# Weight preparation in the prologue: projection splits moved from GpSimd to ScalarE and VectorE, FFN bias loaded with each expert chunk, one shared wait before the staging memory is reused

A Trainium2 kernel in raw Bass, reviewed for correctness before it was run.

## The reference

~~~python
import numpy as np
import jax
import jax.numpy as jnp
def _softmax(x, axis=-1):
    return jax.nn.softmax(x, axis=axis)
def _gelu(x):
    return jax.nn.gelu(x, approximate=True)
def _silu(x):
    return jax.nn.silu(x)
def _sigmoid(x):
    return jax.nn.sigmoid(x)
def _layernorm(x, axis=-1, eps=1e-05):
    m = jnp.mean(x, axis=axis, keepdims=True)
    v = jnp.var(x, axis=axis, keepdims=True)
    return (x - m) / jnp.sqrt(v + eps)
def _scatter_add(tgt, idx, src, axis=0):
    return tgt.at[idx].add(src)
def _segment_sum(src, seg, n):
    return jax.ops.segment_sum(src, seg, n)
kernel_name = 'mk_audio_tower_d1_tok_audfeat768_r4_6ced37'
def setup_inputs(seed: int=0):
    np.random.seed(seed)
    _w = jnp.asarray
    def _rec_inputs():
        import jax
        import jax.numpy as jnp
        _rk = jax.random.key(seed)
        x = -0.000392918 + 0.999932 * jax.random.normal(jax.random.fold_in(_rk, 1), (64, 256, 128), jnp.float32)
        return x
    x = _rec_inputs()
    def _L0_tok_setup():
        import jax, jax.numpy as jnp
        import numpy as np
        PATCH_LEN = 16
        STRIDE = 8
        EPS = 1e-05
        key = jax.random.key(seed)
        k1, k2, k3 = jax.random.split(key, 3)
        B, S, F = (32, 1024, 128)
        d_model = 192
        patch_dim = PATCH_LEN * F
        x = jax.random.normal(k1, (B, S, F), dtype=jnp.float32)
        W = jax.random.normal(k2, (d_model, patch_dim), dtype=jnp.float32) * (1.0 / np.sqrt(patch_dim))
        b = jax.random.normal(k3, (d_model,), dtype=jnp.float32) * 0.01
        gamma = jnp.ones((d_model,), dtype=jnp.float32)
        beta = jnp.zeros((d_model,), dtype=jnpp.float32) if False else jnp.zeros((d_model,), dtype=jnp.float32)
        return {'x': x, 'W': W, 'b': b, 'gamma': gamma, 'beta': beta}
    _L0_tok_all = _L0_tok_setup()
    _L0_tok_in = {k: v for k, v in _L0_tok_all.items() if k in ('W', 'b', 'gamma', 'beta')}
    del _L0_tok_all
    def _L0_attn_setup():
        import jax, jax.numpy as jnp
        import numpy as np
        D_MODEL = 192
        D_STATE = 64
        D_CONV = 4
        EXPAND = 2
        HEADDIM = 64
        D_INNER = EXPAND * D_MODEL
        NHEADS = D_INNER // HEADDIM
        CONV_DIM = D_INNER + 2 * D_STATE
        D_IN_PROJ = 2 * D_INNER + 2 * D_STATE + NHEADS
        BATCH, SEQLEN = (2, 256)
        EPS = 1e-05
        def _forward(x, ln_w, ln_b, W_in, conv_w, conv_b, dt_bias, A_log, D, rms_w, W_out):
            b, l, _ = x.shape
            mu = jnp.mean(x, -1, keepdims=True)
            var = jnp.mean((x - mu) ** 2, -1, keepdims=True)
            xn = (x - mu) * jax.lax.rsqrt(var + EPS) * ln_w + ln_b
            zxbcdt = xn @ W_in
            z = zxbcdt[..., :D_INNER]
            xBC = zxbcdt[..., D_INNER:D_INNER + CONV_DIM]
            dt_raw = zxbcdt[..., -NHEADS:]
            xp = jnp.pad(xBC, ((0, 0), (D_CONV - 1, 0), (0, 0)))
            xBC = sum((xp[:, k:k + l, :] * conv_w[:, k] for k in range(D_CONV))) + conv_b
            xBC = jax.nn.silu(xBC)
            xh = xBC[..., :D_INNER].reshape(b, l, NHEADS, HEADDIM)
            Bm = xBC[..., D_INNER:D_INNER + D_STATE]
            Cm = xBC[..., D_INNER + D_STATE:]
            dt = jax.nn.softplus(dt_raw + dt_bias)
            A = -jnp.exp(A_log)
            decay = jnp.exp(dt * A)
            def step(h, inp):
                dec_t, dt_t, x_t, B_t, C_t = inp
                h = h * dec_t[..., None, None] + (dt_t[..., None] * x_t)[..., None] * B_t[:, None, None, :]
                y = jnp.einsum('bhpn,bn->bhp', h, C_t)
                return (h, y)
            h0 = jnp.zeros((b, NHEADS, HEADDIM, D_STATE), x.dtype)
            seq = (decay.transpose(1, 0, 2), dt.transpose(1, 0, 2), xh.transpose(1, 0, 2, 3), Bm.transpose(1, 0, 2), Cm.transpose(1, 0, 2))
            _, ys = jax.lax.scan(step, h0, seq)
            y = ys.transpose(1, 0, 2, 3) + D[None, None, :, None] * xh
            y = y.reshape(b, l, D_INNER)
            g = y * jax.nn.silu(z)
            g = g * jax.lax.rsqrt(jnp.mean(g * g, -1, keepdims=True) + EPS) * rms_w
            return g @ W_out + x
        key = jax.random.key(seed)
        ks = jax.random.split(key, 8)
        n = lambda i, shape, s: jax.random.normal(ks[i], shape, jnp.float32) * s
        return {'x': n(0, (BATCH, SEQLEN, D_MODEL), 1.0), 'ln_w': jnp.ones((D_MODEL,), jnp.float32), 'ln_b': jnp.zeros((D_MODEL,), jnp.float32), 'W_in': n(1, (D_MODEL, D_IN_PROJ), 0.02), 'conv_w': n(2, (CONV_DIM, D_CONV), 0.2), 'conv_b': jnp.zeros((CONV_DIM,), jnp.float32), 'dt_bias': n(3, (NHEADS,), 0.5), 'A_log': jnp.log(jnp.linspace(1.0, 16.0, NHEADS, dtype=jnp.float32)), 'D': jnp.ones((NHEADS,), jnp.float32), 'rms_w': jnp.ones((D_INNER,), jnp.float32), 'W_out': n(4, (D_INNER, D_MODEL), 0.02)}
    _L0_attn_all = _L0_attn_setup()
    _L0_attn_in = {k: v for k, v in _L0_attn_all.items() if k in ('ln_w', 'ln_b', 'W_in', 'conv_w', 'conv_b', 'dt_bias', 'A_log', 'D', 'rms_w', 'W_out')}
    del _L0_attn_all
    def _L0_ffn_setup():
        import jax, jax.numpy as jnp
        import numpy as np
        B, T, H, F, E = (128, 32, 192, 768, 3)
        key = jax.random.key(seed)
        ks = jax.random.split(key, 4)
        s = 0.02
        return {'x': jax.random.normal(ks[0], (B, T, H), jnp.float32), 'Wg': jax.random.normal(ks[1], (E, H), jnp.float32) * s, 'W1': jax.random.normal(ks[2], (E, H, F), jnp.float32) * s, 'b1': jnp.zeros((E, F), jnp.float32), 'W2': jax.random.normal(ks[3], (E, F, H), jnp.float32) * s, 'b2': jnp.zeros((E, H), jnp.float32)}
    _L0_ffn_all = _L0_ffn_setup()
    _L0_ffn_in = {k: v for k, v in _L0_ffn_all.items() if k in ('Wg', 'W1', 'b1', 'W2', 'b2')}
    del _L0_ffn_all
    return {'x': x, 'L0_tok_W': _L0_tok_in['W'], 'L0_tok_b': _L0_tok_in['b'], 'L0_tok_gamma': _L0_tok_in['gamma'], 'L0_tok_beta': _L0_tok_in['beta'], 'L0_attn_ln_w': _L0_attn_in['ln_w'], 'L0_attn_ln_b': _L0_attn_in['ln_b'], 'L0_attn_W_in': _L0_attn_in['W_in'], 'L0_attn_conv_w': _L0_attn_in['conv_w'], 'L0_attn_conv_b': _L0_attn_in['conv_b'], 'L0_attn_dt_bias': _L0_attn_in['dt_bias'], 'L0_attn_A_log': _L0_attn_in['A_log'], 'L0_attn_D': _L0_attn_in['D'], 'L0_attn_rms_w': _L0_attn_in['rms_w'], 'L0_attn_W_out': _L0_attn_in['W_out'], 'L0_ffn_Wg': _L0_ffn_in['Wg'], 'L0_ffn_W1': _L0_ffn_in['W1'], 'L0_ffn_b1': _L0_ffn_in['b1'], 'L0_ffn_W2': _L0_ffn_in['W2'], 'L0_ffn_b2': _L0_ffn_in['b2']}
def reference(x, L0_tok_W, L0_tok_b, L0_tok_gamma, L0_tok_beta, L0_attn_ln_w, L0_attn_ln_b, L0_attn_W_in, L0_attn_conv_w, L0_attn_conv_b, L0_attn_dt_bias, L0_attn_A_log, L0_attn_D, L0_attn_rms_w, L0_attn_W_out, L0_ffn_Wg, L0_ffn_W1, L0_ffn_b1, L0_ffn_W2, L0_ffn_b2):
    import jax
    import jax.numpy as jnp
    def _L0_tok_ref(x, W, b, gamma, beta):
        import jax, jax.numpy as jnp
        import numpy as np
        PATCH_LEN = 16
        STRIDE = 8
        EPS = 1e-05
        B, S, F = x.shape
        n_patches = (S - PATCH_LEN) // STRIDE + 1
        idx = jnp.arange(n_patches)[:, None] * STRIDE + jnp.arange(PATCH_LEN)[None, :]
        patches = x[:, idx, :]
        patches = patches.transpose(0, 1, 3, 2).reshape(B, n_patches, F * PATCH_LEN)
        y = jnp.einsum('bnk,dk->bnd', patches, W) + b
        mu = jnp.mean(y, axis=-1, keepdims=True)
        var = jnp.mean(jnp.square(y - mu), axis=-1, keepdims=True)
        y = (y - mu) * jax.lax.rsqrt(var + EPS) * gamma + beta
        return y
    def _L0_attn_ref(x, ln_w, ln_b, W_in, conv_w, conv_b, dt_bias, A_log, D, rms_w, W_out):
        import jax, jax.numpy as jnp
        import numpy as np
        D_MODEL = 192
        D_STATE = 64
        D_CONV = 4
        EXPAND = 2
        HEADDIM = 64
        D_INNER = EXPAND * D_MODEL
        NHEADS = D_INNER // HEADDIM
        CONV_DIM = D_INNER + 2 * D_STATE
        D_IN_PROJ = 2 * D_INNER + 2 * D_STATE + NHEADS
        BATCH, SEQLEN = (2, 256)
        EPS = 1e-05
        def _forward(x, ln_w, ln_b, W_in, conv_w, conv_b, dt_bias, A_log, D, rms_w, W_out):
            b, l, _ = x.shape
            mu = jnp.mean(x, -1, keepdims=True)
            var = jnp.mean((x - mu) ** 2, -1, keepdims=True)
            xn = (x - mu) * jax.lax.rsqrt(var + EPS) * ln_w + ln_b
            zxbcdt = xn @ W_in
            z = zxbcdt[..., :D_INNER]
            xBC = zxbcdt[..., D_INNER:D_INNER + CONV_DIM]
            dt_raw = zxbcdt[..., -NHEADS:]
            xp = jnp.pad(xBC, ((0, 0), (D_CONV - 1, 0), (0, 0)))
            xBC = sum((xp[:, k:k + l, :] * conv_w[:, k] for k in range(D_CONV))) + conv_b
            xBC = jax.nn.silu(xBC)
            xh = xBC[..., :D_INNER].reshape(b, l, NHEADS, HEADDIM)
            Bm = xBC[..., D_INNER:D_INNER + D_STATE]
            Cm = xBC[..., D_INNER + D_STATE:]
            dt = jax.nn.softplus(dt_raw + dt_bias)
            A = -jnp.exp(A_log)
            decay = jnp.exp(dt * A)
            def step(h, inp):
                dec_t, dt_t, x_t, B_t, C_t = inp
                h = h * dec_t[..., None, None] + (dt_t[..., None] * x_t)[..., None] * B_t[:, None, None, :]
                y = jnp.einsum('bhpn,bn->bhp', h, C_t)
                return (h, y)
            h0 = jnp.zeros((b, NHEADS, HEADDIM, D_STATE), x.dtype)
            seq = (decay.transpose(1, 0, 2), dt.transpose(1, 0, 2), xh.transpose(1, 0, 2, 3), Bm.transpose(1, 0, 2), Cm.transpose(1, 0, 2))
            _, ys = jax.lax.scan(step, h0, seq)
            y = ys.transpose(1, 0, 2, 3) + D[None, None, :, None] * xh
            y = y.reshape(b, l, D_INNER)
            g = y * jax.nn.silu(z)
            g = g * jax.lax.rsqrt(jnp.mean(g * g, -1, keepdims=True) + EPS) * rms_w
            return g @ W_out + x
        return _forward(x, ln_w, ln_b, W_in, conv_w, conv_b, dt_bias, A_log, D, rms_w, W_out)
    def _L0_ffn_ref(x, Wg, W1, b1, W2, b2):
        import jax, jax.numpy as jnp
        import numpy as np
        B, T, H, F, E = (128, 32, 192, 768, 3)
        scores = jax.nn.softmax(jnp.mean(x, axis=1) @ Wg.T, axis=-1)
        _, idx = jax.lax.top_k(scores, 1)
        sel = idx[:, 0]
        h = jax.nn.gelu(jnp.einsum('bth,ehf->betf', x, W1) + b1[None, :, None, :], approximate=False)
        y = jnp.einsum('betf,efh->beth', h, W2) + b2[None, :, None, :]
        w = scores * jax.nn.one_hot(sel, E, dtype=scores.dtype)
        out = jnp.einsum('beth,be->bth', y, w)
        return out
    h = _L0_tok_ref(x, L0_tok_W, L0_tok_b, L0_tok_gamma, L0_tok_beta)
    h = h + _L0_attn_ref(_layernorm(h, axis=-1), L0_attn_ln_w, L0_attn_ln_b, L0_attn_W_in, L0_attn_conv_w, L0_attn_conv_b, L0_attn_dt_bias, L0_attn_A_log, L0_attn_D, L0_attn_rms_w, L0_attn_W_out)
    h = h + _L0_ffn_ref(_layernorm(h, axis=-1), L0_ffn_Wg, L0_ffn_W1, L0_ffn_b1, L0_ffn_W2, L0_ffn_b2)
    return h
_drawn_inputs = setup_inputs
def setup_inputs(seed=0):
    import zlib
    import numpy as np
    out = dict(_drawn_inputs(seed))
    spreads = {'L0_tok_gamma': (1.0, 0.2),
     'L0_tok_beta': (0.0, 0.1),
     'L0_attn_ln_w': (1.0, 0.2),
     'L0_attn_ln_b': (0.0, 0.329),
     'L0_attn_conv_b': (0.0, 0.1),
     'L0_attn_D': (1.0, 0.6),
     'L0_attn_rms_w': (1.0, 0.2),
     'L0_ffn_b1': (0.0, 0.8),
     'L0_ffn_b2': (0.0, 0.473)}
    factors = {'L0_tok_b': 5.425,
     'L0_attn_dt_bias': 33.25,
     'L0_attn_A_log': 64.0,
     'L0_ffn_Wg': 2.843,
     'L0_ffn_W1': 4.143,
     'L0_ffn_W2': 3.807}
    for name, (base, spread) in spreads.items():
        noise = np.random.default_rng([zlib.crc32(name.encode()), seed]).standard_normal(out[name].shape)
        drawn = base * np.exp(spread * noise) if base else spread * noise
        out[name] = jnp.asarray(drawn.astype(out[name].dtype))
    for name, factor in factors.items():
        out[name] = (out[name] * factor).astype(out[name].dtype)
    return out
~~~

## The kernel before

This version passed the check below.

Parts that the change does not touch are left out, as marked.

~~~python
from contextlib import ExitStack
import concourse.bass as bass
from concourse import mybir
F32 = mybir.dt.float32
F32R = mybir.dt.float32r
I32 = mybir.dt.int32
U32 = mybir.dt.uint32
ALU = mybir.AluOpType
ACT = mybir.ActivationFunctionType
AX = mybir.AxisListType
ds = bass.ds
EPS = 1e-5
LOG_MAX = 88.6
RATE_UNIT = 2.0 ** 64
DECAY_MAX = 1024.0
LOG1P_TERMS = [1 / 17, 1 / 15, 1 / 13, 1 / 11, 1 / 9, 1 / 7, 1 / 5, 1 / 3]
def need(eng, s, n):
    if isinstance(n, int) and n <= 0:
        return
    eng.wait_ge(s, n)
class Steps:
    def __init__(self, eng, s, per, index):
# ... lines 23 to 27 left out
    def settle(self):
        self.eng.wait_ge(self.s, self.base + self.n)
    def then(self, ins):
        self.did(ins)
        self.settle()
def audio_tower(nc, x, tok_W, tok_b, tok_gamma, tok_beta, ln_w, ln_b, W_in, conv_w, conv_b, dt_bias,
                A_log, D, rms_w, W_out, Wg, W1, b1, W2, b2, out):
    NSEQ, S, F = x.shape
    DM, KP = tok_W.shape
    PL = KP // F
    ST = PL // 2
    NP = (S - PL) // ST + 1
    BLK = S // ST
    SB = 128 // BLK
    T = SB * NP
    NG = NSEQ // (2 * SB)
    T2 = 2 * T
    DH = DM // 2
    DI = W_out.shape[0]
    NC = DI // 128
    H = D.shape[0]
    HD = DI // H
    NS = (conv_w.shape[0] - DI) // 2
    WI = W_in.shape[1]
    TAPS = conv_w.shape[1]
    NE, _, FF = W1.shape
    FC = FF // 128
    FH = FF // 2
    NTOK = NSEQ * NP
    NT = NSEQ // SB + NE - 1
    SLOTS = NT * SB
    ROW = DM + 2
    MISS = 4096
    CH = NC + 1
    NCH = CH + NC
    assert F == 128 and BLK * SB == 128 and 2 * NS == 128 and H == 2 * NC and HD == 64
    assert MISS > NTOK and NT % 2 == 0 and TAPS == 4
    hid = nc.dram_tensor("hid", (NTOK, ROW), F32, kind="Internal").ap()
    out_rows = out.rearrange("b n d -> (b n) d")
    ctx = ExitStack()
    with ctx:
        def sb(name, shape, dt=F32, stack=ctx):
            return stack.enter_context(nc.sbuf_tensor(name, shape, dt))
        def sem(name):
            return ctx.enter_context(nc.semaphore(name))
        bank = [ctx.enter_context(nc.psum_tensor(f"bank{i}", [128, 512], F32)) for i in range(8)]
# ... lines 74 to 85 left out
        WDT = sb("WDT", [DH, 2, H])
# ... lines 87 to 89 left out
        dtb = sb("dtb", [T, H])
        alog = sb("alog", [T, H])
        expa = sb("expa", [T, H])
        alogc = sb("alogc", [T, H])
        rate = sb("rate", [T, H])
        lnw = sb("lnw", [DH, 2])
        lnb = sb("lnb", [DH, 2])
        cw = sb("cw", [128, CH, TAPS])
        cb = sb("cb", [128, CH])
        Dc = sb("Dc", [128, NC])
        rmsw = sb("rmsw", [128, NC])
        WO = sb("WO", [128, NC, DM])
        WT = sb("WT", [128, PL, 2 * DM], F32R)
        WIh = sb("WIh", [DH, 2, WI], F32R)
        WIl = sb("WIl", [DH, 2, WI], F32R)
        W1h = sb("W1h", [DH + 1, NE * 2 * FF], F32R)
        W1l = sb("W1l", [DH + 1, NE * 2 * FF], F32R)
        W2s = sb("W2s", [128, NE * FC, 2 * DM], F32R)
        w1raw = sb("w1raw", [DH, FF])
        w2raw = sb("w2raw", [128, NE, DM])
        WgT = sb("WgT", [DH, 2, NE])
        b2c = sb("b2c", [T, NE * DM])
        skip = sb("skip", [T, 2 * NG, DM])
        means = sb("means", [DH, 2, NSEQ])
        tri = sb("tri", [NSEQ, NSEQ])
        k4 = sb("k4", [NSEQ, NSEQ // SB])
        iota_s = sb("iota_s", [NSEQ, SLOTS])
        iota_t = sb("iota_t", [T, NP])
        rowid = sb("rowid", [NSEQ, T])
        one = ExitStack()
        xraw = sb("xraw", [128, 2, ST * F], stack=one)
        xTh = sb("xTh", [128, 2, ST * 128], F32R, one)
        xTl = sb("xTl", [128, 2, ST * 128], F32R, one)
        raw = ExitStack()
        wtraw = sb("wtraw", [DH, 2, KP], stack=raw)
        wiraw = sb("wiraw", [DH, 2, WI], stack=raw)
        b1raw = sb("b1raw", [DH + 1, NE * FF], stack=raw)
        woraw = sb("woraw", [128, NC, DM], stack=raw)
        raw.close()
        emb = sb("emb", [T, 2, DM], stack=one)
        h0 = sb("h0", [T, 2, DM], stack=one)
        xc = sb("xc", [T, 2, DM], stack=one)
        an = sb("an", [T, 2, DM], stack=one)
        st0 = sb("st0", [T, 2, 6], stack=one)
        mv0 = sb("mv0", [T, 2, 2], stack=one)
        st1 = sb("st1", [T, 2, 6], stack=one)
# ... lines 136 to 142 left out
        acc = sb("acc", [128, CH, T2], stack=one)
        xs = sb("xs", [128, NC, T2], stack=one)
        zs = sb("zs", [128, NC, T2], stack=one)
        BC = sb("BC", [128, T2], stack=one)
        CT = sb("CT", [NS, T2], stack=one)
# ... lines 148 to 195 left out
        bT = (bank[0], bank[1])
        bE = bank[2]
        bX = bank[3]
        bP = (bank[4], bank[5])
        bY = (bank[6], bank[7])
        bIn = (bP[0], bP[1], bP[0], bP[1], bY[0], bY[1], bP[0])
        c_const = sem("c_const")
        c_wt = sem("c_wt")
        c_wi = sem("c_wi")
        c_b1 = sem("c_b1")
        c_x = [sem("c_x0"), sem("c_x1")]
        c_C = sem("c_C")
        c_w1 = sem("c_w1")
        c_w2 = sem("c_w2")
        c_hid = sem("c_hid")
        p_ident = sem("p_ident")
        p_mask = sem("p_mask")
        p_idle = sem("p_idle")
        p_wi = sem("p_wi")
        v_mask = sem("v_mask")
        a_expa = sem("a_expa")
        t_wt = sem("t_wt")
        a_wt = sem("a_wt")
        v_wt = sem("v_wt")
        v_alog = sem("v_alog")
        v_wo = sem("v_wo")
        t_x = sem("t_x")
        a_xh = sem("a_xh")
# ... lines 224 to 274 left out
        EMB, EMB_READ, EMB_STAT = 4, 2, 4
        VLN, VLN_H0, VLN_STAT, VLN_XC, VLN_AN = 5, 1, 3, 4, 5
        LNP, LNP_RS0, LNP_H0, LNP_RS1, LNP_SKIP = 8, 2, 4, 7, 8
        SP, SP_DT = 17, 15
        OV, OV_MS, OV_ROWS, OV_STAT = 10, 1, 8, 8
        PO, PO_RR, PO_R = 3, 1, 3
        CONSTS = 18
# ... lines 282 to 285 left out
        HT = FC // 2 * T
        R_SCORE, R_PICK, R_PLACE = 1, 2, 3
        VR_LOGIT = 3 + 3
        VR_CHOICE = VR_LOGIT + 4 + 2 * NE
        VR_PLACE = VR_CHOICE + NE + 7
        VR_TILE = VR_PLACE + NE
        VR_ALL = VR_TILE + 5
        def stage_one_done(eng):
            eng.wait_ge(c_hid, 32 * NG)
            eng.wait_ge(t_mean, NG)
            eng.wait_ge(v_mean, NG)
        def tiles(eng, at, first):
            for s in range(first, 4):
                at(s, s % 2)
# ... lines 300 to 310 left out
        def stage_two_pool(pool):
# ... lines 312 to 318 left out
            def at(s, par):
                if tile(s + 3):
                    i, p = s + 3, (par + 1) % 2
                    need(pool, v_b, left_by(i, 2))
                    gp.tensor_copy(idg[:, p:p + 1], idx[:, ds(i, 1)]).then_inc(p_id, 1)
                    pool.wait_ge(p_id, i + 1)
                    apart(pool)
# ... lines 326 to 329 left out
                if tile(s - 2):
                    i, p = s - 2, par
                    need(pool, c_s[p], 16 * turns(i, p))
                    gp.tensor_copy(ids[:, p:p + 1], idx[:, ds(i, 1)]).then_inc(p_is, 1)
                    pool.wait_ge(p_is, i + 1)
                    pool.wait_ge(v_fin, 3 * i + 3)
# ... lines 336 to 341 left out
        def stage_two_act(act):
# ... lines 343 to 347 left out
            def at(s, par):
# ... lines 349 to 353 left out
                if tile(s + 1):
                    i, p = s + 1, (par + 1) % 2
                    act.wait_ge(t_b, i + 1)
                    need(act, t_up, left_by(i, 2))
                    ac.activation(bTh[0:DH, p, :], eB[0:DH, 0:2 * T], ACT.Copy).then_inc(a_b, 1)
                if tile(s):
                    gelu(0)
# ... lines 361 to 370 left out
        def stage_two_dve(dve):
# ... lines 372 to 432 left out
            def at(s, par):
                if tile(s + 1):
# ... lines 435 to 437 left out
                    ve.tensor_tensor(bTl[0:DH, p, :], eB[0:DH, 0:2 * T], bTh[0:DH, p, :].bitcast(F32),
                                     ALU.subtract).then_inc(v_bl, 1)
                if tile(s + 2):
                    i, p = s + 2, par
                    dve.wait_ge(c_g[p], 16 * (turns(i, p) + 1))
                    need(dve, t_b, left_by(i))
                    ve.tensor_scalar(bb[:, p, :], rows[:, p, 0:DM], rows[:, p, DM:DM + 1],
                                     rows[:, p, DM + 1:DM + 2], ALU.subtract, ALU.mult).then_inc(v_b, 1)
                    ve.tensor_copy(resid[:, ds(i, 1), :], rows[:, p:p + 1, 0:DM]).then_inc(v_b, 1)
                if tile(s - 2):
                    fin(s - 2, par)
# ... lines 449 to 457 left out
        def stage_two_pe(pe):
# ... lines 459 to 472 left out
            pe.wait_ge(p_clear, 3)
            pe.wait_ge(p_w1, 2 * 2 * NE)
            def at(s, par):
                def up(f, e):
# ... lines 477 to 498 left out
                if tile(s - 2):
# ... lines 500 to 503 left out
                    def rest(c):
                        te.matmul(eD[p][0:T, DM:2 * DM], hTl[:, p, c * T:(c + 1) * T],
                                  W2s[:, ds(e_down * FC + c, 1), 0:DM].rearrange("p a d -> p (a d)"),
                                  start=False, stop=False, skip_group_check=True)
                    for c in range(FC):
                        if c > 0:
                            rest(c)
                        last = te.matmul(eD[p][0:T, 0:2 * DM], hTh[:, p, c * T:(c + 1) * T],
                                         W2s[:, ds(e_down * FC + c, 1), :].rearrange("p a d -> p (a d)"),
                                         start=(c == 0), stop=(c == FC - 1), skip_group_check=True)
                        if c == 0:
# ... lines 515 to 520 left out
                        need(pe, v_hl, 2 * (i - 1) + f + 1)
                        for c in range(FC // 2):
                            last = te.transpose(eH[f][:, c * T:(c + 1) * T],
                                                hg[:, p, f * FH + c * 128:f * FH + (c + 1) * 128], ident[0:T, 0:T])
                        last.then_inc(t_h, 1)
                if tile(s):
                    up(1, e)
            tiles(pe, at, -1)
        block = ctx.enter_context(nc.Block())
        def bodies(eng, body, first, end, last):
            for g in range(first):
                body(g)
            with eng.Fori(first, end) as g:
                body(g)
            for g in range(end, last + 1):
                body(g)
        def at_index(ap, k):
            return ap[k] if isinstance(k, int) else ap[ds(k, 1)].squeeze(0)
        def apart(eng):
            cell = idle[0:1, 0:1] if eng is nc.vector else idle[0:1, 1:2]
            eng.tensor_tensor(cell, cell, cell, ALU.mult)
        def live(g):
            return not isinstance(g, int) or 0 <= g < NG
        @block.sync
        def _(sp):
            x_t = x.rearrange("(k b) (m r) f -> k m b (r f)", b=SB, r=ST)
            def load_x(k, j):
                need(sp, t_x, 2 * (k - 1))
                sp.dma_start(xraw[:, j, :], at_index(x_t, k)).then_inc(c_x[j], 16)
            sp.dma_start(wtraw[:, :, :], tok_W.rearrange("(c p) k -> p c k", p=DH)).then_inc(c_wt, 16)
            load_x(0, 0)
            load_x(1, 1)
            sp.dma_start(wiraw[:, :, :], W_in.rearrange("(c p) k -> p c k", p=DH)).then_inc(c_wi, 16)
            sp.dma_start(b1raw[DH:DH + 1, :],
                         b1.rearrange("e f -> (e f)").rearrange("(a n) -> a n", a=1)).then_inc(c_b1, 16)
            for dst, src in ((tokb, tok_b), (gamma, tok_gamma), (beta, tok_beta), (dtb, dt_bias),
                             (alog, A_log)):
                sp.dma_start(dst[:, :], src.partition_broadcast(T)).then_inc(c_const, 16)
            sp.dma_start(b2c[:, :], b2.rearrange("e d -> (e d)").partition_broadcast(T)).then_inc(c_const, 16)
            sp.dma_start(woraw[:, :, :], W_out.rearrange("(c p) d -> p c d", p=128)).then_inc(c_const, 16)
            with nc.allow_non_contiguous_dma(reason="small constants by partition"):
                sp.dma_start(lnw[:, :], ln_w.rearrange("(c p) -> p c", p=DH)).then_inc(c_const, 16)
                sp.dma_start(lnb[:, :], ln_b.rearrange("(c p) -> p c", p=DH)).then_inc(c_const, 16)
                sp.dma_start(cw[:, 0, :], conv_w[DI:DI + 128, :]).then_inc(c_const, 16)
                sp.dma_start(cw[:, 1:CH, :], conv_w[0:DI, :].rearrange("(c p) k -> p c k", p=128))\
                  .then_inc(c_const, 16)
                sp.dma_start(cb[:, 0:1], conv_b[DI:DI + 128].rearrange("(p a) -> p a", a=1))\
                  .then_inc(c_const, 16)
                sp.dma_start(cb[:, 1:CH], conv_b[0:DI].rearrange("(c p) -> p c", p=128)).then_inc(c_const, 16)
                sp.dma_start(rmsw[:, :], rms_w.rearrange("(c p) -> p c", p=128)).then_inc(c_const, 16)
                for half in range(2):
                    sp.dma_start(Dc[half * HD:(half + 1) * HD, :],
                                 D.rearrange("(c a) -> a c", a=2)[half, :].partition_broadcast(HD))\
                      .then_inc(c_const, 16)
                for c in range(2):
                    sp.dma_start(WgT[:, c, :], Wg[:, c * DH:(c + 1) * DH].rearrange("e p -> p e"))\
                      .then_inc(c_const, 16)
            sp.dma_start(w1raw[:, :], W1.rearrange("e (c p) f -> (e c) p f", p=DH)[0, :, :]).then_inc(c_w1, 16)
            sp.dma_start(w2raw[:, :, :], W2.rearrange("e (c p) d -> p (e c) d", p=128)[:, 0:NE, :])\
              .then_inc(c_w2, 16)
            w1_t = W1.rearrange("e (c p) f -> (e c) p f", p=DH)
            w2_t = W2.rearrange("e (c p) d -> p (e c) d", p=128)
            hid_t = hid.rearrange("(k b n) r -> k n b r", b=SB, n=NP)
            def body(g):
                if not isinstance(g, int) or g < NG - 1:
                    load_x(2 * g + 2, 0)
                    load_x(2 * g + 3, 1)
                if not isinstance(g, int) or g == 2:
                    sp.wait_ge(p_w1, 2 * (g - 1))
                    sp.dma_start(w1raw[:, :], w1_t[ds(g - 1, 1), :, :].rearrange("a p f -> (a p) f")
                                 if not isinstance(g, int) else w1_t[g - 1, :, :]).then_inc(c_w1, 16)
                    sp.dma_start(w2raw[:, :, :], w2_t[:, ds((g - 1) * NE, NE), :]).then_inc(c_w2, 16)
                if live(g - 1):
                    q = g - 1
                    sp.wait_ge(a_si, CH * q + 1)
                    need(sp, t_sd, 4 * (q - 1) + 1)
                    sp.dma_start(CT[:, :], BC[NS:2 * NS, :]).then_inc(c_C, 16)
                if live(g - 3):
                    u = g - 3
                    sp.wait_ge(v_o, OV * u + OV_STAT)
                    sp.wait_ge(p_o, PO * u + PO_R)
                    for j in range(2):
                        sp.dma_start(at_index(hid_t, 2 * u + j), hrow[:, j, :]).then_inc(c_hid, 16)
            bodies(sp, body, 3, NG - 1, NG + 2)
            for p in range(2):
                sp.wait_ge(c_s[p], 16 * (NT // 2))
        @block.gpsimd
        def _(pool):
# ... lines 609 to 620 left out
            pool.wait_ge(p_mask, 7)
            gp.affine_select(out=later[:, :], in_=ones[0:T, 0:NP], compare_op=ALU.is_gt, fill=0.0, base=0,
                             pattern=[[SB, NP]], channel_multiplier=-1).then_inc(p_mask, 1)
            gp.affine_select(out=tri[:, :], in_=ones[0:NSEQ, 0:NSEQ], compare_op=ALU.is_gt, fill=0.0, base=0,
                             pattern=[[1, NSEQ]], channel_multiplier=-1).then_inc(p_mask, 1)
            for dst, pattern, base, by_row in ((k4, [[SB, NSEQ // SB]], 0, 0), (iota_s, [[1, SLOTS]], 0, 0),
                                               (iota_t, [[1, NP]], 0, 0), (rowid, [[0, T]], -MISS, NP)):
                gp.iota(dst[:, :], pattern=pattern, base=base, channel_multiplier=by_row,
                        allow_small_or_imprecise_dtypes=True).then_inc(p_mask, 1)
            pool.wait_ge(c_wi, 16)
            st = Steps(pool, p_wi, 5, 0)
            st.then(gp.tensor_copy(WIh[:, :, :], wiraw[:, :, :]))
            st.did(gp.tensor_tensor(WIl[:, :, :], wiraw[:, :, :], WIh[:, :, :].bitcast(F32), ALU.subtract))
            pool.wait_ge(c_b1, 16)
            b1_in = b1raw[DH:DH + 1, :].rearrange("p (e f) -> p e f", f=FF)
            b1_h = W1h[DH:DH + 1, :].rearrange("p (e c f) -> p e c f", c=2, f=FF)[:, :, 1, :]
            b1_l = W1l[DH:DH + 1, :].rearrange("p (e c f) -> p e c f", c=2, f=FF)[:, :, 1, :]
            st.then(gp.tensor_copy(b1_h, b1_in))
            st.then(gp.tensor_tensor(b1_l, b1_in, b1_h.bitcast(F32), ALU.subtract))
            st.then(gp.tensor_copy(WDT[:, :, :], wiraw[:, :, WI - H:WI]))
            pool.wait_ge(c_const, 16 * CONSTS)
            pool.wait_ge(t_wt, PL // 2)
            def root_a(k, j):
                st = Steps(pool, p_ln, LNP, k)
                pool.wait_ge(v_emb, EMB * k + EMB_STAT)
                st.then(gp.tensor_tensor(rs0[:, j, 0:1], mv0[:, j, 1:2], eps[0:T, 0:1], ALU.add))
                st.did(gp.tensor_tensor(rs0[:, j, 1:2], rs0[:, j, 0:1], neg_half[0:T, 0:1], ALU.pow))
                assert st.n == LNP_RS0
            def scale(k, j):
                st = Steps(pool, p_ln, LNP, k)
                st.n = LNP_RS0
                pool.wait_ge(v_ln, VLN * k + VLN_H0)
# ... lines 653 to 655 left out
            def root_b(k, j):
                st = Steps(pool, p_ln, LNP, k)
                st.n = LNP_H0
                pool.wait_ge(v_ln, VLN * k + VLN_STAT)
# ... lines 660 to 663 left out
                assert st.n == LNP_RS1
            def add_skip(k, j):
                st = Steps(pool, p_ln, LNP, k)
                st.n = LNP_RS1
                pool.wait_ge(v_ln, VLN * k + VLN_AN)
                st.did(gp.tensor_tensor(skip[:, ds(k, 1), :], h0[:, j:j + 1, :], an[:, j:j + 1, :], ALU.add))
                assert st.n == LNP_SKIP
            def split_experts(i):
                pool.wait_ge(a_w1, 2 * i + 2)
                gp.tensor_tensor(W1l[0:DH, ds(i * FF, FF)], w1raw[:, :],
                                 W1h[0:DH, ds(i * FF, FF)].bitcast(F32), ALU.subtract).then_inc(p_w1, 1)
                gp.tensor_tensor(W2s[:, ds(i * NE, NE), DM:2 * DM], w2raw[:, :, :],
                                 W2s[:, ds(i * NE, NE), 0:DM].bitcast(F32), ALU.subtract).then_inc(p_w1, 1)
            def body(g):
                if live(g - 1):
                    scale(2 * (g - 1) + 1, 1)
                if live(g - 3):
                    pool.wait_ge(v_o, OV * (g - 3) + OV_MS)
                    gp.tensor_tensor(rrms[:, :], msq[:, :], neg_half[0:T, :], ALU.pow).then_inc(p_o, 1)
                if live(g - 1):
# ... lines 684 to 696 left out
                if live(g - 3):
                    u = g - 3
                    st = Steps(pool, p_o, PO, u)
                    st.n = PO_RR
                    pool.wait_ge(v_o, OV * u + OV_STAT)
# ... lines 702 to 711 left out
                if live(g - 1):
                    q = g - 1
                    st = Steps(pool, p_dt, 2, q)
                    pool.wait_ge(v_sp, SP * q + SP_DT)
                    need(pool, v_mix, 4 * (q - 1) + 3)
# ... lines 717 to 727 left out
            stage_two_pool(pool)
        @block.scalar
        def _(act):
            ac = nc.scalar
            for r in range(PL // 2):
                act.wait_ge(t_wt, r + 1)
                ac.activation(WT[:, 2 * r:2 * r + 2, 0:DM],
                              bank[2 + r % 4][:, 0:2 * DM].rearrange("p (t d) -> p t d", t=2),
                              ACT.Copy).then_inc(a_wt, 1)
            act.wait_ge(c_const, 16 * CONSTS)
            act.wait_ge(v_alog, 1)
            ac.activation(expa[:, :], alogc[:, :], ACT.Exp).then_inc(a_expa, 1)
            act.wait_ge(p_wi, 5)
            act.wait_ge(t_wt, PL // 2)
            act.wait_ge(v_wo, NC + 1)
            def high(k, j):
                for h in range(2):
                    act.wait_ge(t_x, 2 * k + h + 1)
                    need(act, t_emb, k - 1)
                    ac.activation(xTh[:, j, h * 512:(h + 1) * 512], bT[h][:, :], ACT.Copy).then_inc(a_xh, 1)
            def body(g):
                if live(g - 2):
                    u = g - 2
                    for j, b in enumerate((bP[1], bY[0])):
                        act.wait_ge(t_sd, 4 * u + 3 + j)
                        need(act, t_y, 2 * u)
                        ac.activation(xtok[:, j, :], b[0:T, 0:DI], ACT.Copy).then_inc(a_xt, 1)
                if not isinstance(g, int) or 2 <= g <= 7:
                    i = g - 2
                    act.wait_ge(c_w1, 16 * (i + 1))
                    ac.activation(W1h[0:DH, ds(i * FF, FF)], w1raw[:, :], ACT.Copy).then_inc(a_w1, 1)
                    act.wait_ge(c_w2, 16 * (i + 1))
                    ac.activation(W2s[:, ds(i * NE, NE), 0:DM], w2raw[:, :, :], ACT.Copy).then_inc(a_w1, 1)
                if live(g - 1):
                    q = g - 1
                    act.wait_ge(t_xn, q + 1)
                    need(act, v_xn, q)
                    for c in range(2):
                        ac.activation(xnf[:, c, :], bX[0:DH, c * T2:(c + 1) * T2], ACT.Identity,
                                      bias=lnb[:, c:c + 1], scale=lnw[:, c:c + 1]).then_inc(a_xn, 1)
                    act.wait_ge(a_xn, 3 * q + 2)
                    need(act, t_in, NCH * q)
                    ac.activation(xnh[:, :, :], xnf[:, :, :], ACT.Copy).then_inc(a_xn, 1)
                if live(g + 1):
                    high(2 * g + 2, 0)
                if live(g - 1):
                    act.wait_ge(v_dtv, q + 1)
                    need(act, v_sp, SP * q)
                    ac.activation(dtw[:, 0, :], dtv[:, :, :].rearrange("p u h -> p (u h)"), ACT.Abs)\
                      .then_inc(a_dt, 1)
                    act.wait_ge(a_dt, 3 * q + 1)
                    ac.activation(dtw[:, 1, :], dtw[:, 0, :], ACT.Exp, scale=-1.0).then_inc(a_dt, 1)
                    def start(i):
                        act.wait_ge(t_in, NCH * q + i + 1)
                        need(act, v_cv, 3 * CH * (q - 1) + 3 * (i + 1))
                        ac.activation(taps[:, i, :], bP[i % 2][:, 0:T2], ACT.Copy).then_inc(a_cv, 1)
                        need(act, a_si, CH * (q - 1) + i + 1)
                        ac.activation(acc[:, i, :], bP[i % 2][:, 0:T2], ACT.Identity, bias=cb[:, i:i + 1],
# ... lines 786 to 796 left out
                    def gate(i):
                        act.wait_ge(t_in, NCH * q + CH + i + 1)
                        need(act, v_gate, 4 * q)
                        ac.activation(zs[:, i, :], bIn[CH + i][:, 0:T2], ACT.Silu).then_inc(a_z, 1)
                    start(0)
                    start(1)
# ... lines 803 to 808 left out
                if live(g - 2):
                    u = g - 2
                    act.wait_ge(v_gate, 4 * u + 4)
                    need(act, t_out, u)
                    ac.activation(gsq[:, :, :], gated[:, :, :], ACT.Square).then_inc(a_sq, 1)
                if live(g - 1):
                    gate(1)
                    silu(2)
                    gate(2)
                    silu(3)
                    act.wait_ge(v_sp, SP * q + SP)
                    need(act, p_dt, 2 * q)
                    ac.activation(dec[:, :], dtA[:, :, :].rearrange("p u h -> p (u h)"), ACT.Exp,
                                  scale=-RATE_UNIT).then_inc(a_dt, 1)
                if live(g + 1):
                    high(2 * g + 3, 1)
            high(0, 0)
            high(1, 1)
            bodies(act, body, 3, NG - 1, NG + 1)
            stage_two_act(act)
        @block.vector
        def _(dve):
            ve = nc.vector
            dve.wait_ge(p_ident, 2)
            ve.tensor_reduce(eye[:, :], ident[0:T, 0:T].rearrange("p (n q) -> p n q", q=SB), AX.X, ALU.add)\
              .then_inc(v_mask, 1)
            ve.tensor_reduce(seq_of[:, :], ident[0:T, 0:T].rearrange("p (n q) -> p q n", q=SB), AX.X, ALU.add)\
              .then_inc(v_mask, 1)
            dve.wait_ge(v_mask, 2)
            ve.tensor_copy(same[:, :].rearrange("p (n q) -> p n q", q=SB),
                           seq_of[:, :].unsqueeze(1).broadcast_to((T, NP, SB))).then_inc(v_mask, 1)
            ve.tensor_scalar(mean_of[:, :], seq_of[:, :], 1.0 / NP, None, ALU.mult).then_inc(v_mask, 1)
            dve.wait_ge(v_mask, 4)
            dve.wait_ge(p_idle, 1)
            dve.wait_ge(p_mask, 8)
            for r in range(PL // 2):
                dve.wait_ge(a_wt, r + 1)
                ve.tensor_tensor(WT[:, 2 * r:2 * r + 2, DM:2 * DM],
                                 bank[2 + r % 4][:, 0:2 * DM].rearrange("p (t d) -> p t d", t=2),
                                 WT[:, 2 * r:2 * r + 2, 0:DM].bitcast(F32), ALU.subtract).then_inc(v_wt, 1)
            dve.wait_ge(c_const, 16 * CONSTS)
            ve.tensor_scalar(alogc[:, :], alog[:, :], LOG_MAX, None, ALU.min).then_inc(v_alog, 1)
            dve.wait_ge(a_expa, 1)
            ve.tensor_scalar(rate[:, :], expa[:, :], 1.0 / RATE_UNIT, None, ALU.mult).then_inc(v_wo, 1)
            for c in range(NC):
                ve.tensor_scalar(WO[:, c, :], woraw[:, c, :], rmsw[:, c:c + 1], None, ALU.mult)\
                  .then_inc(v_wo, 1)
            dve.wait_ge(v_wo, NC + 1)
            dve.wait_ge(p_wi, 5)
            dve.wait_ge(t_wt, PL // 2)
            def low(k, j):
                for h in range(2):
                    dve.wait_ge(a_xh, 2 * k + h + 1)
                    need(dve, t_emb, k - 1)
                    ve.tensor_tensor(xTl[:, j, h * 512:(h + 1) * 512], bT[h][:, :],
                                     xTh[:, j, h * 512:(h + 1) * 512].bitcast(F32), ALU.subtract)\
                      .then_inc(v_xl, 1)
            def embed_a(k, j):
                st = Steps(dve, v_emb, EMB, k)
                dve.wait_ge(t_emb, k + 1)
                need(dve, p_ln, LNP * (k - 2) + LNP_RS0)
# ... lines 870 to 875 left out
            def norm_a(k, j):
                st = Steps(dve, v_ln, VLN, k)
                dve.wait_ge(p_ln, LNP * k + LNP_RS0)
                need(dve, p_ln, LNP * (k - 2) + LNP_SKIP)
                st.did(ve.tensor_scalar(h0[:, j, :], emb[:, j, :], mv0[:, j, 0:1], rs0[:, j, 1:2],
                                        ALU.subtract, ALU.mult))
                assert st.n == VLN_H0
            def statistics_b(k, j):
# ... lines 884 to 935 left out
            def gating_y(u):
# ... lines 937 to 939 left out
                for c in range(NC):
                    dve.wait_ge(t_y, 2 * u + (1 if c < 2 else 2))
                    y = bY[0][:, c * T2:(c + 1) * T2] if c < 2 else bY[1][:, 0:T2]
                    st.did(ve.scalar_tensor_tensor(gated[:, c, :], xs[:, c, :], Dc[:, c:c + 1], y,
                                                   ALU.mult, ALU.add))
            def gating_z(u):
                st = Steps(dve, v_gate, 4, u)
                st.n = NC
                st.settle()
                dve.wait_ge(a_z, NC * u + NC)
                st.did(ve.tensor_tensor(gated[:, :, :], gated[:, :, :], zs[:, :, :], ALU.mult))
            def step_sizes(q):
# ... lines 952 to 1077 left out
                    convolve(g - 1, 3)
                    for n in range(3 * CH, SP):
                        softplus(g - 1, n)
                if live(g - 3):
                    average(g - 3)
                if live(g):
                    embed_a(2 * g + 1, 1)
                    norm_a(2 * g + 1, 1)
            low(0, 0)
            bodies(dve, body, 4, NG - 1, NG + 2)
            stage_two_dve(dve)
        @block.tensor
        def _(pe):
            te = nc.tensor
            pe.wait_ge(p_ident, 2)
            pe.wait_ge(c_wt, 16)
            for r in range(PL // 2):
                need(pe, v_wt, r - 3)
                for t in range(2):
                    for c in range(2):
                        last = te.transpose(bank[2 + r % 4][:, (2 * t + c) * DH:(2 * t + c + 1) * DH],
                                            wtraw[:, c, :].rearrange("p (f t) -> p t f", t=PL)[:, 2 * r + t, :],
                                            ident[0:DH, 0:DH])
                last.then_inc(t_wt, 1)
            def turn_x(k, j, g):
                pe.wait_ge(c_x[j], 16 * (g + 1))
                for h in range(2):
# ... lines 1105 to 1108 left out
                    last.then_inc(t_x, 1)
            def embed(k, j, taps=(0, PL)):
                if isinstance(k, int) and k == 0:
                    pe.wait_ge(v_wt, PL // 2)
                if taps[0] == 0:
                    pe.wait_ge(v_xl, 2 * k + 2)
# ... lines 1115 to 1117 left out
                for t in range(*taps):
# ... lines 1119 to 1122 left out
                    last = te.matmul(bE[0:T, 0:2 * DM], hi[:, t % ST, w], WT[:, t, :],
                                     start=(t == 0), stop=(t == PL - 1), skip_group_check=True)
                    if t == 0:
                        te.matmul(bE[0:T, DM:2 * DM], lo[:, t % ST, w], WT[:, t, 0:DM],
                                  start=False, stop=False, skip_group_check=True)
                if taps[1] == PL:
                    last.then_inc(t_emb, 1)
            def turn_norms(q):
                pe.wait_ge(v_ln, VLN * (2 * q + 1) + VLN_XC)
                need(pe, v_mix, 4 * (q - 1) + 1)
                need(pe, v_dtv, q)
                for j in range(2):
                    for c in range(2):
                        last = te.transpose(bX[0:DH, c * T2 + j * T:c * T2 + (j + 1) * T],
                                            xc[:, j, c * DH:(c + 1) * DH], ident[0:T, 0:T])
                last.then_inc(t_xn, 1)
            def step_size_inputs(q):
                if isinstance(q, int) and q == 0:
                    pe.wait_ge(p_wi, 5)
                pe.wait_ge(a_xn, 3 * q + 3)
                for j in range(2):
                    for c in range(2):
                        last = te.matmul(bX[0:T, 2 * T2 + j * H:2 * T2 + (j + 1) * H],
                                         xnf[:, c, j * T:(j + 1) * T], WDT[:, c, :],
                                         start=(c == 0), stop=(c == 1))
                last.then_inc(t_dt, 1)
            def project(q, chunks):
                pe.wait_ge(v_xn, q + 1)
                cols = [2 * DI] + [DI + 128 * i for i in range(NC)] + [128 * i for i in range(NC)]
                for i in chunks:
                    col = cols[i]
# ... lines 1154 to 1157 left out
                    elif i < CH or i == CH + 2:
                        pe.wait_ge(a_cv, 2 * CH * q + 2 * ((2 if i > CH else i - 2) + 1))
                    else:
                        need(pe, v_gate, 4 * (q - 1) + 3)
                    n = 0
                    for c in range(2):
                        for w, a in ((WIh, xnh), (WIh, xnl), (WIl, xnh)):
                            last = te.matmul(bIn[i][:, 0:T2], w[:, c, col:col + 128], a[:, c, :],
                                             start=(n == 0), stop=(n == 5))
                            n += 1
                    last.then_inc(t_in, 1)
            def prepare(u):
# ... lines 1170 to 1183 left out
                pe.wait_ge(a_si, CH * u + CH)
                pe.wait_ge(a_z, NC * u + 2)
                for j, b in enumerate((bP[1], bY[0])):
                    for c in range(NC):
# ... lines 1188 to 1204 left out
            def average(u):
                if isinstance(u, int) and u == 0:
                    pe.wait_ge(v_mask, 4)
                pe.wait_ge(v_o, OV * u + OV)
                pe.wait_ge(v_dtv, min(u + 3, NG) if isinstance(u, int) else u + 3)
                need(pe, v_mean, u)
                for j in range(2):
# ... lines 1212 to 1216 left out
            def emit(u):
                if isinstance(u, int) and u == 0:
                    pe.wait_ge(v_wo, NC + 1)
                pe.wait_ge(a_sq, u + 1)
                for j in range(2):
# ... lines 1222 to 1229 left out
            def body(g):
# ... lines 1231 to 1255 left out
                if live(g - 2):
                    pe.wait_ge(a_z, NC * (min(g, NG) if isinstance(g, int) else g))
                if live(g - 2):
                    emit(g - 2)
# ... lines 1260 to 1265 left out
_INS = ['x', 'L0_tok_W', 'L0_tok_b', 'L0_tok_gamma', 'L0_tok_beta', 'L0_attn_ln_w', 'L0_attn_ln_b',
        'L0_attn_W_in', 'L0_attn_conv_w', 'L0_attn_conv_b', 'L0_attn_dt_bias', 'L0_attn_A_log', 'L0_attn_D',
        'L0_attn_rms_w', 'L0_attn_W_out', 'L0_ffn_Wg', 'L0_ffn_W1', 'L0_ffn_b1', 'L0_ffn_W2', 'L0_ffn_b2']
def kernel(**inputs):
# ... lines 1270 to 1275 left out
    for name in _INS:
        a = _np.ascontiguousarray(inputs[name])
        arrays[f"in_{name}"] = a
        args.append(nc.dram_tensor(f"in_{name}", a.shape, _mybir.dt.from_np(a.dtype), kind="ExternalInput").ap())
# ... lines 1280 to 1282 left out
    args.append(nc.dram_tensor("out_0", shape, _mybir.dt.float32, kind="ExternalOutput").ap())
# ... lines 1284 to 1287 left out
~~~

## The change

The change takes the input-projection high/low split and the step-size weights off GpSimd. ScalarE now makes `WIh` and `WDT`, and VectorE makes `WIl`, interleaved with the first turned input blocks. The FFN bias no longer has its own staging buffer: each `load_experts(i)` puts `b1[i // 2]` in row `DH` of `w1raw`, so the existing high/low split covers it.

~~~diff
--- before.py
+++ after.py
@@ -104,9 +104,9 @@
         WIl = sb("WIl", [DH, 2, WI], F32R)
         W1h = sb("W1h", [DH + 1, NE * 2 * FF], F32R)
         W1l = sb("W1l", [DH + 1, NE * 2 * FF], F32R)
         W2s = sb("W2s", [128, NE * FC, 2 * DM], F32R)
-        w1raw = sb("w1raw", [DH, FF])
+        w1raw = sb("w1raw", [DH + 1, FF])
         w2raw = sb("w2raw", [128, NE, DM])
         WgT = sb("WgT", [DH, 2, NE])
         b2c = sb("b2c", [T, NE * DM])
         skip = sb("skip", [T, 2 * NG, DM])
@@ -122,9 +122,8 @@
         xTl = sb("xTl", [128, 2, ST * 128], F32R, one)
         raw = ExitStack()
         wtraw = sb("wtraw", [DH, 2, KP], stack=raw)
         wiraw = sb("wiraw", [DH, 2, WI], stack=raw)
-        b1raw = sb("b1raw", [DH + 1, NE * FF], stack=raw)
         woraw = sb("woraw", [128, NC, DM], stack=raw)
         raw.close()
         emb = sb("emb", [T, 2, DM], stack=one)
         h0 = sb("h0", [T, 2, DM], stack=one)
@@ -201,18 +200,18 @@
         bIn = (bP[0], bP[1], bP[0], bP[1], bY[0], bY[1], bP[0])
         c_const = sem("c_const")
         c_wt = sem("c_wt")
         c_wi = sem("c_wi")
-        c_b1 = sem("c_b1")
         c_x = [sem("c_x0"), sem("c_x1")]
         c_C = sem("c_C")
         c_w1 = sem("c_w1")
         c_w2 = sem("c_w2")
         c_hid = sem("c_hid")
         p_ident = sem("p_ident")
         p_mask = sem("p_mask")
         p_idle = sem("p_idle")
-        p_wi = sem("p_wi")
+        a_wi = sem("a_wi")
+        v_wi = sem("v_wi")
         v_mask = sem("v_mask")
         a_expa = sem("a_expa")
         t_wt = sem("t_wt")
         a_wt = sem("a_wt")
@@ -526,8 +525,13 @@
                 if tile(s):
                     up(1, e)
             tiles(pe, at, -1)
         block = ctx.enter_context(nc.Block())
+        def raw_weights_read(eng):
+            eng.wait_ge(t_wt, PL // 2)
+            eng.wait_ge(a_wi, 2)
+            eng.wait_ge(v_wi, 1)
+            eng.wait_ge(v_wo, NC + 1)
         def bodies(eng, body, first, end, last):
             for g in range(first):
                 body(g)
             with eng.Fori(first, end) as g:
@@ -550,10 +554,8 @@
             sp.dma_start(wtraw[:, :, :], tok_W.rearrange("(c p) k -> p c k", p=DH)).then_inc(c_wt, 16)
             load_x(0, 0)
             load_x(1, 1)
             sp.dma_start(wiraw[:, :, :], W_in.rearrange("(c p) k -> p c k", p=DH)).then_inc(c_wi, 16)
-            sp.dma_start(b1raw[DH:DH + 1, :],
-                         b1.rearrange("e f -> (e f)").rearrange("(a n) -> a n", a=1)).then_inc(c_b1, 16)
             for dst, src in ((tokb, tok_b), (gamma, tok_gamma), (beta, tok_beta), (dtb, dt_bias),
                              (alog, A_log)):
                 sp.dma_start(dst[:, :], src.partition_broadcast(T)).then_inc(c_const, 16)
             sp.dma_start(b2c[:, :], b2.rearrange("e d -> (e d)").partition_broadcast(T)).then_inc(c_const, 16)
@@ -574,23 +576,23 @@
                       .then_inc(c_const, 16)
                 for c in range(2):
                     sp.dma_start(WgT[:, c, :], Wg[:, c * DH:(c + 1) * DH].rearrange("e p -> p e"))\
                       .then_inc(c_const, 16)
-            sp.dma_start(w1raw[:, :], W1.rearrange("e (c p) f -> (e c) p f", p=DH)[0, :, :]).then_inc(c_w1, 16)
-            sp.dma_start(w2raw[:, :, :], W2.rearrange("e (c p) d -> p (e c) d", p=128)[:, 0:NE, :])\
-              .then_inc(c_w2, 16)
             w1_t = W1.rearrange("e (c p) f -> (e c) p f", p=DH)
             w2_t = W2.rearrange("e (c p) d -> p (e c) d", p=128)
+            def load_experts(i):
+                sp.dma_start(w1raw[0:DH, :], at_index(w1_t, i)).then_inc(c_w1, 16)
+                sp.dma_start(w1raw[DH:DH + 1, :], b1[ds(i // 2, 1), :]).then_inc(c_w1, 16)
+                sp.dma_start(w2raw[:, :, :], w2_t[:, ds(i * NE, NE), :]).then_inc(c_w2, 16)
+            load_experts(0)
             hid_t = hid.rearrange("(k b n) r -> k n b r", b=SB, n=NP)
             def body(g):
                 if not isinstance(g, int) or g < NG - 1:
                     load_x(2 * g + 2, 0)
                     load_x(2 * g + 3, 1)
                 if not isinstance(g, int) or g == 2:
                     sp.wait_ge(p_w1, 2 * (g - 1))
-                    sp.dma_start(w1raw[:, :], w1_t[ds(g - 1, 1), :, :].rearrange("a p f -> (a p) f")
-                                 if not isinstance(g, int) else w1_t[g - 1, :, :]).then_inc(c_w1, 16)
-                    sp.dma_start(w2raw[:, :, :], w2_t[:, ds((g - 1) * NE, NE), :]).then_inc(c_w2, 16)
+                    load_experts(g - 1)
                 if live(g - 1):
                     q = g - 1
                     sp.wait_ge(a_si, CH * q + 1)
                     need(sp, t_sd, 4 * (q - 1) + 1)
@@ -626,21 +628,9 @@
             for dst, pattern, base, by_row in ((k4, [[SB, NSEQ // SB]], 0, 0), (iota_s, [[1, SLOTS]], 0, 0),
                                                (iota_t, [[1, NP]], 0, 0), (rowid, [[0, T]], -MISS, NP)):
                 gp.iota(dst[:, :], pattern=pattern, base=base, channel_multiplier=by_row,
                         allow_small_or_imprecise_dtypes=True).then_inc(p_mask, 1)
-            pool.wait_ge(c_wi, 16)
-            st = Steps(pool, p_wi, 5, 0)
-            st.then(gp.tensor_copy(WIh[:, :, :], wiraw[:, :, :]))
-            st.did(gp.tensor_tensor(WIl[:, :, :], wiraw[:, :, :], WIh[:, :, :].bitcast(F32), ALU.subtract))
-            pool.wait_ge(c_b1, 16)
-            b1_in = b1raw[DH:DH + 1, :].rearrange("p (e f) -> p e f", f=FF)
-            b1_h = W1h[DH:DH + 1, :].rearrange("p (e c f) -> p e c f", c=2, f=FF)[:, :, 1, :]
-            b1_l = W1l[DH:DH + 1, :].rearrange("p (e c f) -> p e c f", c=2, f=FF)[:, :, 1, :]
-            st.then(gp.tensor_copy(b1_h, b1_in))
-            st.then(gp.tensor_tensor(b1_l, b1_in, b1_h.bitcast(F32), ALU.subtract))
-            st.then(gp.tensor_copy(WDT[:, :, :], wiraw[:, :, WI - H:WI]))
-            pool.wait_ge(c_const, 16 * CONSTS)
-            pool.wait_ge(t_wt, PL // 2)
+            raw_weights_read(pool)
             def root_a(k, j):
                 st = Steps(pool, p_ln, LNP, k)
                 pool.wait_ge(v_emb, EMB * k + EMB_STAT)
                 st.then(gp.tensor_tensor(rs0[:, j, 0:1], mv0[:, j, 1:2], eps[0:T, 0:1], ALU.add))
@@ -669,10 +659,10 @@
                 st.did(gp.tensor_tensor(skip[:, ds(k, 1), :], h0[:, j:j + 1, :], an[:, j:j + 1, :], ALU.add))
                 assert st.n == LNP_SKIP
             def split_experts(i):
                 pool.wait_ge(a_w1, 2 * i + 2)
-                gp.tensor_tensor(W1l[0:DH, ds(i * FF, FF)], w1raw[:, :],
-                                 W1h[0:DH, ds(i * FF, FF)].bitcast(F32), ALU.subtract).then_inc(p_w1, 1)
+                gp.tensor_tensor(W1l[:, ds(i * FF, FF)], w1raw[:, :],
+                                 W1h[:, ds(i * FF, FF)].bitcast(F32), ALU.subtract).then_inc(p_w1, 1)
                 gp.tensor_tensor(W2s[:, ds(i * NE, NE), DM:2 * DM], w2raw[:, :, :],
                                  W2s[:, ds(i * NE, NE), 0:DM].bitcast(F32), ALU.subtract).then_inc(p_w1, 1)
             def body(g):
                 if live(g - 1):
@@ -733,14 +723,8 @@
                 act.wait_ge(t_wt, r + 1)
                 ac.activation(WT[:, 2 * r:2 * r + 2, 0:DM],
                               bank[2 + r % 4][:, 0:2 * DM].rearrange("p (t d) -> p t d", t=2),
                               ACT.Copy).then_inc(a_wt, 1)
-            act.wait_ge(c_const, 16 * CONSTS)
-            act.wait_ge(v_alog, 1)
-            ac.activation(expa[:, :], alogc[:, :], ACT.Exp).then_inc(a_expa, 1)
-            act.wait_ge(p_wi, 5)
-            act.wait_ge(t_wt, PL // 2)
-            act.wait_ge(v_wo, NC + 1)
             def high(k, j):
                 for h in range(2):
                     act.wait_ge(t_x, 2 * k + h + 1)
                     need(act, t_emb, k - 1)
@@ -753,10 +737,10 @@
                         need(act, t_y, 2 * u)
                         ac.activation(xtok[:, j, :], b[0:T, 0:DI], ACT.Copy).then_inc(a_xt, 1)
                 if not isinstance(g, int) or 2 <= g <= 7:
                     i = g - 2
-                    act.wait_ge(c_w1, 16 * (i + 1))
-                    ac.activation(W1h[0:DH, ds(i * FF, FF)], w1raw[:, :], ACT.Copy).then_inc(a_w1, 1)
+                    act.wait_ge(c_w1, 32 * (i + 1))
+                    ac.activation(W1h[:, ds(i * FF, FF)], w1raw[:, :], ACT.Copy).then_inc(a_w1, 1)
                     act.wait_ge(c_w2, 16 * (i + 1))
                     ac.activation(W2s[:, ds(i * NE, NE), 0:DM], w2raw[:, :, :], ACT.Copy).then_inc(a_w1, 1)
                 if live(g - 1):
                     q = g - 1
@@ -822,9 +806,16 @@
                                   scale=-RATE_UNIT).then_inc(a_dt, 1)
                 if live(g + 1):
                     high(2 * g + 3, 1)
             high(0, 0)
+            act.wait_ge(c_wi, 16)
+            ac.activation(WIh[:, :, :], wiraw[:, :, :], ACT.Copy).then_inc(a_wi, 1)
             high(1, 1)
+            ac.activation(WDT[:, :, :], wiraw[:, :, WI - H:WI], ACT.Copy).then_inc(a_wi, 1)
+            act.wait_ge(c_const, 16 * CONSTS)
+            act.wait_ge(v_alog, 1)
+            ac.activation(expa[:, :], alogc[:, :], ACT.Exp).then_inc(a_expa, 1)
+            raw_weights_read(act)
             bodies(act, body, 3, NG - 1, NG + 1)
             stage_two_act(act)
         @block.vector
         def _(dve):
@@ -845,18 +836,8 @@
                 dve.wait_ge(a_wt, r + 1)
                 ve.tensor_tensor(WT[:, 2 * r:2 * r + 2, DM:2 * DM],
                                  bank[2 + r % 4][:, 0:2 * DM].rearrange("p (t d) -> p t d", t=2),
                                  WT[:, 2 * r:2 * r + 2, 0:DM].bitcast(F32), ALU.subtract).then_inc(v_wt, 1)
-            dve.wait_ge(c_const, 16 * CONSTS)
-            ve.tensor_scalar(alogc[:, :], alog[:, :], LOG_MAX, None, ALU.min).then_inc(v_alog, 1)
-            dve.wait_ge(a_expa, 1)
-            ve.tensor_scalar(rate[:, :], expa[:, :], 1.0 / RATE_UNIT, None, ALU.mult).then_inc(v_wo, 1)
-            for c in range(NC):
-                ve.tensor_scalar(WO[:, c, :], woraw[:, c, :], rmsw[:, c:c + 1], None, ALU.mult)\
-                  .then_inc(v_wo, 1)
-            dve.wait_ge(v_wo, NC + 1)
-            dve.wait_ge(p_wi, 5)
-            dve.wait_ge(t_wt, PL // 2)
             def low(k, j):
                 for h in range(2):
                     dve.wait_ge(a_xh, 2 * k + h + 1)
                     need(dve, t_emb, k - 1)
@@ -1083,8 +1064,19 @@
                 if live(g):
                     embed_a(2 * g + 1, 1)
                     norm_a(2 * g + 1, 1)
             low(0, 0)
+            dve.wait_ge(a_wi, 1)
+            ve.tensor_tensor(WIl[:, :, :], wiraw[:, :, :], WIh[:, :, :].bitcast(F32), ALU.subtract)\
+              .then_inc(v_wi, 1)
+            dve.wait_ge(c_const, 16 * CONSTS)
+            ve.tensor_scalar(alogc[:, :], alog[:, :], LOG_MAX, None, ALU.min).then_inc(v_alog, 1)
+            for c in range(NC):
+                ve.tensor_scalar(WO[:, c, :], woraw[:, c, :], rmsw[:, c:c + 1], None, ALU.mult)\
+                  .then_inc(v_wo, 1)
+            dve.wait_ge(a_expa, 1)
+            ve.tensor_scalar(rate[:, :], expa[:, :], 1.0 / RATE_UNIT, None, ALU.mult).then_inc(v_wo, 1)
+            raw_weights_read(dve)
             bodies(dve, body, 4, NG - 1, NG + 2)
             stage_two_dve(dve)
         @block.tensor
         def _(pe):
@@ -1137,9 +1129,10 @@
                                             xc[:, j, c * DH:(c + 1) * DH], ident[0:T, 0:T])
                 last.then_inc(t_xn, 1)
             def step_size_inputs(q):
                 if isinstance(q, int) and q == 0:
-                    pe.wait_ge(p_wi, 5)
+                    pe.wait_ge(a_wi, 2)
+                    pe.wait_ge(v_wi, 1)
                 pe.wait_ge(a_xn, 3 * q + 3)
                 for j in range(2):
                     for c in range(2):
                         last = te.matmul(bX[0:T, 2 * T2 + j * H:2 * T2 + (j + 1) * H],
~~~

## The check

The check is the build for the chip, then a run in the instruction-level simulator with its race detector on. The run must end, and the outputs must be finite and agree with the reference within bounds. The ways it can end:

A. it passes
B. a data race: two accesses to the same memory (SBUF, PSUM or DRAM) that nothing orders, a PSUM bank conflict among them
C. a semaphore race: a wait that different increments can meet, or an increment or clear that is not ordered with a wait and can change what the wait sees
D. deadlock or hang: instructions wait on each other for ever, whether the build finds the cycle, the simulator stops, or the run times out
E. NaN or inf turns up in an output or on the way
F. wrong values: finite, but they differ from the reference by more than the check allows
G. a read of memory that was never written or still holds another tile's data, or an access out of bounds
H. the build refuses the kernel: no space, an operand or instruction that the hardware rules do not allow, or a check of the builder such as low-precision accumulation
I. the chip stops the program with an error

## The review, before the run

Sizes: DH=96, NE=3, FF=768, NG=8, NC=3, PL=16.

**Reused staging memory (highest risk).** `wtraw`, `wiraw` and `woraw` are freed by `raw.close()`, and `emb`, `h0`, `acc`, `xs`, `zs` and others lie over them. Their readers are:
- PE transposes of `wtraw`, closed by `t_wt` = 8.
- Two ScalarE copies of `wiraw`, closed by `a_wi` = 2.
- The VectorE subtract into `WIl`, closed by `v_wi` = 1.
- Three VectorE products from `woraw`, plus `rate`, closed by `v_wo` = 4.

`raw_weights_read` waits for exactly these on Pool, ScalarE and VectorE, ahead of each engine's first body. SP's write of `CT` waits on `a_si`, which ScalarE raises after the helper. Dropping `b1raw` moves `woraw` down and shrinks the reused region.

**Deadlock in the new prologue.**
- ScalarE: `high(0,0)`, `c_wi`, `WIh`, `high(1,1)`, `WDT`, then `v_alog`, `expa`, helper.
- VectorE: `low(0,0)`, `a_wi` 1, `WIl`, `alogc`, `WO`, `a_expa`, `rate`, helper.

`v_alog` needs only `a_wi` 1 and the constants, so the `alogc`/`expa`/`rate` exchange has no cycle. VectorE now enters its body only after `a_wi` 2, hence after `high(1,1)` and the PE's second turn. That turn must not depend on VectorE's body. It should need only `c_x[1]` and `low(0,0)` freeing banks 0 and 1. An `embed(0)` ahead of it needs only `v_wt` and `v_xl` 2.

**Expert loads.** `load_experts` runs for i=0 before the bodies, i=1 at g=2, and i=2..5 in the loop g=3..6, six in all. Each adds 32 to `c_w1`, and ScalarE waits `32 * (i + 1)` for i=0..5, ending at 192. The next load waits `p_w1 >= 2 * (g - 1)`, meaning Pool finished both splits of the previous chunk, which itself followed `a_w1`. So `w1raw` is not overwritten while in use, and no later increment can meet an earlier wait. Two transfers sharing `c_w1` is safe because only the full sum is awaited.

**Bias placement.** Chunk i is (e, c) = (i // 2, i % 2), so `b1[i // 2]` is the right row. Old code wrote only the c=1 chunks. Row `DH` of c=0 was apparently never written and would have been NaN if multiplied, so the c=0 matmul must read only `0:DH`. The extra copy there is then harmless. PE's `p_w1` wait of 12 covers row `DH` in both W1 halves.

**Symbolic `i // 2`.** In the loop `i` is `g - 1`, and the slice `ds(i // 2, 1)` needs floor division of a loop value in a DRAM address. Values are 1,1,2,2, in bounds. `turns(i, p)` in stage two appears to need a similar division. This is the place that deserves the least trust, with the unseen c=0 row range next.

**PE readers.** `step_size_inputs(0)` waits `a_wi` 2 and `v_wi` 1; `project` also waits on `v_xn`, which VectorE raises after the helper. `emit` still waits `v_wo` 4.

**Pool and constants.** Pool lost its `c_const` wait, but `v_wo` 4 comes after VectorE's wait for all 18 constants. The count of 18 is unchanged, since `b1` used its own semaphore.

**Shapes, memory, numerics.** `w1raw` is 97 x 768, and both bias DMA sides are [1, 768]. The 97-partition operands start at partition 0, and all their rows are written. ScalarE `Copy` into F32R already produces `xTh`, and the residual subtract is unchanged. `WDT` stays F32.

**PSUM.** Banks 0 and 1 keep the high-then-low order; banks 2 to 5 are still released through `v_wt`.

Chances: A 84%, B 4%, C 1%, D 3%, E 1%, F 2%, G 1%, H 4%, I 0%.

Forecast: A

## The result

The version passed the check.

## Why

The build and the run settle the verdict. The reasons below come from the printed lines; most of the body of the PE loop and parts of the other engines' bodies are left out.

**Staging memory that is used again.** `raw.close()` frees `wtraw`, `wiraw` and `woraw`, and later tensors take their place. After the change the readers are on PE, ScalarE and VectorE, and `raw_weights_read` names one count for each kind of reader:
- `eng.wait_ge(t_wt, PL // 2)` covers the eight rounds of transposes of `wtraw`.
- `eng.wait_ge(a_wi, 2)` covers both ScalarE reads of `wiraw`.
- `eng.wait_ge(v_wi, 1)` covers the VectorE subtract.
- `eng.wait_ge(v_wo, NC + 1)` covers three products from `woraw` plus `rate`, four increments in all.

Pool, ScalarE and VectorE each call it before their first body. The writes that the change adds or moves ahead of that point go to `xTh`, `xTl`, `WIh`, `WIl`, `WDT`, `WO`, `alogc`, `expa` and `rate`, all allocated before `raw` opens. With `a_wi` 1 instead of 2, the `WDT` read of `wiraw` would have been covered only indirectly: `expa` stands behind it on ScalarE, and `rate`, the last `v_wo` increment, waits for `a_expa`. Whether that alone would do was not run.

**The prologue exchange.** VectorE waits for `a_wi` 1, issues the subtract and then `alogc`. ScalarE raises that 1 straight after `WIh`, and only later waits for `v_alog`. VectorE then waits for `a_expa`. Had ScalarE issued `expa` ahead of `WIh`, it would have waited for `v_alog` while VectorE waited for `a_wi`, and both would have stopped.

VectorE's body now also follows `high(1, 1)`, through `a_wi` 2. The PE turn that feeds it therefore must not need VectorE's body. Those lines are left out, but the finished run shows that it does not.

**Expert loads.** Each `load_experts(i)` adds 32 to `c_w1`, for i = 0 before the bodies, 1 at g = 2 and 2 to 5 in the loop g = 3 to 6. ScalarE waits for `32 * (i + 1)`. SP reloads only after `sp.wait_ge(p_w1, 2 * (g - 1))`, which means that Pool has split every earlier chunk. Keeping 16 in the ScalarE wait would have let one transfer's increments, or a mix of both, release the first copy before all 97 rows had landed; from i = 1 on, the counts of earlier chunks alone would have met the wait.

**Bias row.** Chunk i is (i // 2, i % 2), so `b1[ds(i // 2, 1), :]` picks the right expert. The bias now also sits in row `DH` of the chunks with i % 2 = 0. If the matching matmul multiplied that row by one, `b1` (spread 0.8) would count twice. The agreement with the reference speaks against that. Whether the matmul skips the row or meets a zero there is not shown.

**PE readers.** `step_size_inputs(0)` waits for `a_wi` 2 and `v_wi` 1, so `WDT`, `WIh` and `WIl` are complete. `emit` still needs `v_wo` at four, and the new order of `WO` and `rate` leaves that sum alone.

**Not settled.** Variants with a wait removed: not run. The gain in time is not shown either.

## On a chip

The code now rounds `WIh` and the bias row into `F32R` on ScalarE where GpSimd did it before. Nothing shown says whether the two engines round alike on a chip or how far that moves the outputs. The pass also gives no chip timing for the new prologue.

## The review in hindsight

The forecast was right. The deciding step was listing every reader of the three staging tensors, matching each with one line of `raw_weights_read`, and then checking that no engine writes reused space before the helper. The count of six loads against `32 * (i + 1)` closed the other large risk.

The place it trusted least, the symbolic `i // 2` in a DRAM slice, was accepted by the build. It had checked that the values stay in bounds, but its argument that the build takes such a division was only an analogy with `turns(i, p)`.

Two points were left conditional because the lines are not printed: that the PE's second turn does not lean on VectorE's body, and how row `DH` is read for the first half of each expert. On the second, "apparently never written and would have been NaN if multiplied" is weaker than it sounds, since a clear in lines left out could have written that row. A stronger question was whether the bias could count twice; the review met it only through that inference, with "The extra copy there is then harmless", and the agreement with the reference supports it.

## What to carry to other kernels

When staging memory is freed and reused while its readers move to other engines, list every reader, give each a count, and make every engine or DMA that writes the reused space wait for all of them, directly or through another wait. When a second transfer joins a semaphore, raise every wait on it to the new full sum, and hold the next load back until the consumers have finished: the Trainium skill, page "DMA: Bandwidth & Descriptors", says that an intermediate value does not tell which bytes have landed. When a prologue is reordered, walk the cross-engine waits in code order and check that no increment stands behind the wait it should release.
